# A change to a kernel

A Trainium2 kernel in Tile for eight cores. Each change is traced through the code before it is run; then its result is given, and at the end why.

## The inputs

From the reference program:

~~~python
kernel_name = 'mk_adaln_d1_jaxref_r4_d3448b'
~~~

The reference program's inputs, by name, type and shape, before any split over the cores:

~~~text
L0_attn_x: bfloat16 [2, 4096, 256]
L0_attn_f_in_proj: bfloat16 [1024, 256]
L0_attn_f_conv_w: bfloat16 [512, 1, 4]
L0_attn_f_conv_b: bfloat16 [512]
L0_attn_f_x_proj: bfloat16 [96, 512]
L0_attn_f_dt_w: bfloat16 [512, 64]
L0_attn_f_dt_b: bfloat16 [512]
L0_attn_f_A_log: bfloat16 [512, 16]
L0_attn_f_D: bfloat16 [512]
L0_attn_f_out_proj: bfloat16 [256, 512]
L0_attn_b_in_proj: bfloat16 [1024, 256]
L0_attn_b_conv_w: bfloat16 [512, 1, 4]
L0_attn_b_conv_b: bfloat16 [512]
L0_attn_b_x_proj: bfloat16 [96, 512]
L0_attn_b_dt_w: bfloat16 [512, 64]
L0_attn_b_dt_b: bfloat16 [512]
L0_attn_b_A_log: bfloat16 [512, 16]
L0_attn_b_D: bfloat16 [512]
L0_attn_b_out_proj: bfloat16 [256, 512]
L0_attn_ln_g: bfloat16 [256]
L0_attn_ln_b: bfloat16 [256]
L0_ffn_w1_w: bfloat16 [1024, 256]
L0_ffn_w1_s: bfloat16 [1024]
L0_ffn_w2_w: bfloat16 [1024, 256]
L0_ffn_w2_s: bfloat16 [1024]
L0_ffn_h1_w: bfloat16 [1024, 1024]
L0_ffn_h1_s: bfloat16 [1024]
L0_ffn_h2_w: bfloat16 [1024, 1024]
L0_ffn_h2_s: bfloat16 [1024]
L0_ffn_w3_w: bfloat16 [256, 1024]
L0_ffn_w3_s: bfloat16 [256]
L0_c: bfloat16 [2, 256]
L0_wmod: bfloat16 [256, 1536]
~~~

## The kernel

This version passes the check below.

~~~python
from concourse import mybir
import concourse.bass as bass
from concourse.kernels.custom_comms.mesh import tile_mesh_allgather_device, tile_mesh_alltoall_device
F = mybir.dt.float32
BF = mybir.dt.bfloat16
ACT = mybir.ActivationFunctionType
ALU = mybir.AluOpType
ALLC = ("core_a", "core_b", "hbm")
GROUPS = [list(range(8))]
EPS = 1e-5
NCH = 8
T = 512
def input_shard_spec():
    s = {
        "L0_attn_x": ("core_a", None, None),
        "L0_c": ("core_a", None),
        "L0_ffn_w3_w": (None, ALLC),
    }
    for n in ("w1", "w2", "h1", "h2"):
        s[f"L0_ffn_{n}_w"] = (ALLC, None)
        s[f"L0_ffn_{n}_s"] = (ALLC,)
    return s
def kernel(tc, ins, outs):
    nc = tc.nc
    V, S, G, SP = nc.vector, nc.scalar, nc.gpsimd, nc.sync
    class Counted:
        cols = 0.0
        def matmul(self, out, lhsT, rhs, **k):
            n = 1
            for d in rhs.shape[1:]:
                n *= d
            self.cols += n * rhs.shape[0] / 128
            return nc.tensor.matmul(out, lhsT, rhs, **k)
    PE = Counted()
    ins = {k: v[(slice(None),) * len(v.shape)] for k, v in ins.items()}
    out = outs[0]
    x_in = ins["L0_attn_x"][0].rearrange("(n p) m -> n p m", p=128)
    pid_sp = SP.partition_id()
    dir_sp = (pid_sp // 2) % 2
    half_sp = pid_sp % 2
    k_sp = pid_sp % 4
    pid_v = V.partition_id()
    dir_v = (pid_v // 2) % 2
    pid_a = S.partition_id()
    dir_a = (pid_a // 2) % 2
    base_a = (pid_a // 4) * 4
    from contextlib import ExitStack
    es = ExitStack()
    with es:
        pool = lambda name, bufs, **k: es.enter_context(tc.tile_pool(name=name, bufs=bufs, **k))
        cst = pool("cst", 1)
        dram = pool("dram", 1, space=bass.MemoryType.DRAM)
        dramr = pool("dramr", 2, space=bass.MemoryType.DRAM)
        w1 = pool("w1", 1)
        w2 = pool("w2", 2)
        w3 = pool("w3", 3)
        w4 = pool("w4", 4)
        wa = pool("wa", 4)
        psd = pool("psd", 2, space=bass.MemoryType.PSUM)
        psy = pool("psy", 1, space=bass.MemoryType.PSUM)
        psg = pool("psg", 3, space=bass.MemoryType.PSUM)
        def gbank(name="pg"):
            return psg.tile([128, 512], F, name=name, tag="pg")
        xin = {}
        def load_x(c):
            xt = w2.tile([128, 4, 256], BF, name="xt")
            for k in range(4):
                ti = 4 * c + k
                SP.dma_start(out=xt[:, k, :], in_=x_in[bass.ds(dir_sp * (31 - 2 * ti) + ti, 1)].rearrange("n p m -> (n p) m"))
            xin[c] = xt
        cT = cst.tile([128, 2], BF, name="cT")
        wmod = cst.tile([128, 2, 1536], BF, name="wmod")
        stg = cst.tile([128, 8, 22 * 128], BF, name="stg", tag="wall")
        sf = stg[:].rearrange("p a b -> p (a b)")
        s_ip = sf[:, 0:4096].rearrange("p (k m) -> p k m", m=256)
        s_op = sf[:, 4096:6144].rearrange("p (d h b c) -> p d h b c", d=2, h=2, b=2)
        s_xp = sf[:, 6144:7168].rearrange("p (k c) -> p k c", c=128)
        s_dw = sf[:, 7168:7680].rearrange("p (k r) -> p k r", r=64)
        s_al = sf[:, 7680:7808].rearrange("p (k r) -> p k r", r=16)
        s_cw = sf[:, 7808:7840].rearrange("p (k r) -> p k r", r=4)
        s_cb = sf[:, 7840:7848].rearrange("p (k r) -> p k r", r=1)
        s_db = sf[:, 7848:7856].rearrange("p (k r) -> p k r", r=1)
        s_D = sf[:, 7856:7864].rearrange("p (k r) -> p k r", r=1)
        W = lambda n, i: ins[f"L0_attn_{'fb'[i]}_{n}"]
        SP.dma_start(out=cT[:], in_=ins["L0_c"].rearrange("o (b p) -> p (o b)", p=128))
        for i in range(2):
            S.dma_start(out=s_ip[:, 8 * i:8 * i + 4, :], in_=W("in_proj", i)[0:512, :].rearrange("(h p) m -> p h m", p=128))
        wmod_in = ins["L0_wmod"].rearrange("(b p) e -> p b e", p=128)
        SP.dma_start(out=wmod[:, :, 0:512], in_=wmod_in[:, :, 0:512])
        for i in range(2):
            S.dma_start(out=s_cw[:, 4 * i:4 * i + 4, :], in_=W("conv_w", i).rearrange("(h p) o k -> p h (o k)", p=128))
        load_x(0)
        for i in range(2):
            SP.dma_start(out=s_al[:, 4 * i:4 * i + 4, :], in_=W("A_log", i).rearrange("(h p) r -> p h r", p=128))
        for i in range(2):
            S.dma_start(out=s_xp[0:96, 4 * i:4 * i + 4, :], in_=W("x_proj", i).rearrange("r (h c) -> r h c", c=128))
            SP.dma_start(out=s_ip[:, 8 * i + 4:8 * i + 8, :], in_=W("in_proj", i)[512:1024, :].rearrange("(h p) m -> p h m", p=128))
        for i in range(2):
            S.dma_start(out=s_cb[:, 4 * i:4 * i + 4, :], in_=W("conv_b", i).rearrange("(h p o) -> p h o", p=128, o=1))
            SP.dma_start(out=s_dw[:, 4 * i:4 * i + 4, :], in_=W("dt_w", i).rearrange("(h p) r -> p h r", p=128))
        for i in range(2):
            S.dma_start(out=s_db[:, 4 * i:4 * i + 4, :], in_=W("dt_b", i).rearrange("(h p o) -> p h o", p=128, o=1))
            SP.dma_start(out=s_D[:, 4 * i:4 * i + 4, :], in_=W("D", i).rearrange("(h p o) -> p h o", p=128, o=1))
        load_x(1)
        SP.dma_start(out=wmod[:, :, 512:1536], in_=wmod_in[:, :, 512:1536])
        for i in range(2):
            for b in range(2):
                SP.dma_start(out=s_op[:, i, :, b, :], in_=W("out_proj", i)[128 * b:128 * b + 128, :].rearrange("p (h c) -> p h c", c=256))
        M = mybir.EngineType
        es.enter_context(tc.manual_schedule(engines={M.Activation, M.PE, M.DVE, M.Pool}))
        I = cst.tile([128, 128], BF, name="I")
        IJ = cst.tile([128, 2, 128], BF, name="IJ")
        P = cst.tile([128, 128], BF, name="P")
        mask = cst.tile([128, 32], BF, name="mask")
        G.memset(IJ[:], 1.0)
        G.affine_select(out=IJ[:, 0, :], in_=IJ[:, 0, :], compare_op=ALU.is_equal, fill=0.0, base=0, pattern=[[-1, 128]], channel_multiplier=1)
        G.affine_select(out=IJ[:, 1, :], in_=IJ[:, 1, :], compare_op=ALU.is_equal, fill=0.0, base=-127, pattern=[[1, 128]], channel_multiplier=1)
        halo = cst.tile([128, 2, 3], BF, name="halo")
        G.memset(halo[:], 0.0)
        send = cst.tile([128, 8, 256], BF, name="send")
        V.memset(send[:], 0.0)
        hl = cst.tile([128, 2, 16], F, name="hl")
        V.memset(hl[:], 0.0)
        V.tensor_copy(I[:], IJ[:, 0, :])
        V.tensor_copy(P[:], IJ[:, bass.ds(dir_v, 1), :].rearrange("p a b -> p (a b)"))
        J = IJ[:, 1, :]
        V.tensor_reduce(out=mask[:], in_=IJ[:, 0, :].rearrange("p (q j) -> p j q", q=4), op=ALU.max, axis=mybir.AxisListType.X)
        wd = psd.tile([128, T, 2], F, name="pd")
        def warm_up(n):
            for _ in range(n):
                nc.tensor.matmul(wd[:, 0:256, :], I[:], send[:, 0:2, :], start=True, stop=True, skip_group_check=True)
        warm_up(15)
        half_v = pid_v % 2
        ipx = w3.tile([128, 4, 256], BF, name="ipx", tag="h")
        ipz = w3.tile([128, 2, 256], BF, name="ipz", tag="hc")
        xp = w3.tile([96, 4, 128], BF, name="xp", tag="hc")
        dw = cst.tile([128, 2, 64], BF, name="dw")
        al = cst.tile([128, 2, 16], BF, name="al")
        opw = w3.tile([128, 512], BF, name="opw", tag="hc")
        o4 = dir_v * 4 + half_v * 2
        r4 = dir_v * 4 + 2 - half_v * 2
        o8 = dir_v * 8 + half_v * 2
        r8 = dir_v * 8 + 2 - half_v * 2
        own4 = bass.ds(o4, 2)
        oth4 = bass.ds(r4, 2)
        nh = cst.tile([128, 4], F, name="nh")
        G.memset(nh[:], -0.5)
        xns = {}
        def rstd(var_ap, n, eps, name):
            ve = w2.tile([128, 4], F, name="ve_" + name)
            V.tensor_scalar_add(ve[:, 0:n], var_ap, eps)
            rs = w2.tile([128, 4], F, name="rs_" + name)
            G.tensor_tensor(rs[:, 0:n], ve[:, 0:n], nh[:, 0:n], ALU.pow)
            return rs
        def norm(c):
            xt = xin.pop(c)
            st = w2.tile([128, 4, 6], F, name="st")
            mv = w2.tile([128, 4, 2], F, name="mv")
            for k in range(4):
                V.bn_stats(st[:, k, :], xt[:, k, :])
                if k == 1:
                    yield
            for k in range(4):
                V.bn_aggr(mv[:, k, :], st[:, k, :])
            rs = rstd(mv[:, :, 1], 4, EPS, "p")
            yield
            nm = w2.tile([128, 4], F, name="nm")
            if c >= 2:
                V.scalar_tensor_tensor(nm[:], mv[:, :, 0], -1.0, rs[:], ALU.mult, ALU.mult)
            xn = xns[c] = w1.tile([128, 4, 256], BF, name="xn")
            for k in range(4):
                if c < 2:
                    V.tensor_scalar(xn[:, k, :], xt[:, k, :], mv[:, k, 0:1], rs[:, k:k + 1], ALU.subtract, ALU.mult)
                else:
                    S.activation(xn[:, k, :], xt[:, k, :], ACT.Identity, bias=nm[:, k:k + 1], scale=rs[:, k:k + 1])
            if c + 2 < NCH:
                load_x(c + 2)
            yield
        n0 = norm(0)
        next(n0)
        cwf = cst.tile([128, 16], F, name="cwf")
        cw3 = cwf[:].rearrange("p (k r) -> p k r", r=4)
        V.tensor_copy(cw3[:, 0:2], s_cw[:, own4, :])
        V.tensor_copy(cw3[:, 2:4], s_cw[:, oth4, :])
        next(n0)
        V.tensor_copy(ipx[:, 0:2], s_ip[:, bass.ds(o8, 2), :])
        V.tensor_copy(ipx[:, 2:4], s_ip[:, bass.ds(r8, 2), :])
        dg = wa.tile([128, 16, 128], BF, name="dg", tag="a")
        for tap in range(4):
            for g in range(4):
                i = 4 * g + tap
                (V if tap < 3 else G).tensor_scalar_mul(dg[:, i, :], I[:], cwf[:, i:i + 1])
        Wt = cst.tile([128, 4, 2, 512], BF, name="Wt")
        def fold_conv(tap):
            for mb in range(2):
                pw = gbank()
                warm_up(1)
                for g in range(4):
                    PE.matmul(pw[:, g * 128:(g + 1) * 128], ipx[:, g, mb * 128:(mb + 1) * 128], dg[:, g * 4 + tap, :], start=True, stop=True)
                if mb == 0:
                    V.tensor_copy(Wt[:, tap, mb, :], pw[:])
                else:
                    S.copy(Wt[:, tap, mb, :], pw[:])
        csf = cst.tile([128, 2], F, name="csf")
        S.activation(csf[:], cT[:], ACT.Silu)
        V.tensor_copy(al[:], s_al[:, own4, :])
        Aneg = cst.tile([128, 32], F, name="Aneg")
        S.activation(Aneg[:], al[:].rearrange("p a b -> p (a b)"), ACT.Exp)
        fold_conv(0)
        csp = cst.tile([128, 3, 2], BF, name="csp")
        r1 = cst.tile([128, 2], F, name="r1")
        r2 = cst.tile([128, 2], F, name="r2")
        V.tensor_copy(csp[:, 0], csf[:])
        V.tensor_sub(r1[:], csf[:], csp[:, 0])
        V.tensor_copy(csp[:, 1], r1[:])
        V.tensor_sub(r2[:], r1[:], csp[:, 1])
        V.tensor_copy(csp[:, 2], r2[:])
        modp = cst.tile([128, 4, 2], F, name="modp")
        def mods(i0):
            pm = gbank()
            for i in (i0, i0 + 1):
                v = (1, 0, 4, 3)[i]
                for mb in range(2):
                    n = 0
                    for part in range(3):
                        for kb in range(2):
                            PE.matmul(pm[:, i * 2 + mb:i * 2 + mb + 1], wmod[:, kb, v * 256 + mb * 128:v * 256 + mb * 128 + 128], csp[:, part, kb:kb + 1], start=(n == 0), stop=(n == 5))
                            n += 1
            V.tensor_copy(modp[:, i0:i0 + 2, :].rearrange("p a b -> p (a b)"), pm[:, 2 * i0:2 * i0 + 4])
            V.tensor_scalar_add(modp[:, i0:i0 + 1, :], modp[:, i0:i0 + 1, :], 1.0)
        fold_conv(1)
        mods(0)
        next(n0)
        CA, SA, CB, SB = (lambda mb, i=i: modp[:, i, mb:mb + 1] for i in range(4))
        cbf = cst.tile([128, 4], F, name="cbf")
        V.tensor_copy(cbf[:, 0:2].unsqueeze(2), s_cb[:, own4, :])
        V.tensor_copy(cbf[:, 2:4].unsqueeze(2), s_cb[:, oth4, :])
        fold_conv(2)
        fold_conv(3)
        dbDf = cst.tile([128, 2, 2], F, name="dbDf")
        Wz = cst.tile([128, 2, 256], BF, name="Wz")
        xpA = cst.tile([128, 4, 96], BF, name="xpA")
        dwT = cst.tile([64, 2, 128], BF, name="dwT")
        opT = cst.tile([128, 2, 256], BF, name="opT")
        dD = cst.tile([128, 2, 128], BF, name="dD")
        def prep_rest():
            V.tensor_copy(xp[:, 0:2], s_xp[0:96, own4, :])
            V.tensor_copy(xp[:, 2:4], s_xp[0:96, oth4, :])
            V.tensor_copy(ipz[:], s_ip[:, bass.ds(o8 + 4, 2), :])
            V.tensor_copy(dw[:], s_dw[:, own4, :])
            V.tensor_copy(dbDf[:, 0, :].unsqueeze(2), s_db[:, own4, :])
            V.tensor_copy(dbDf[:, 1, :].unsqueeze(2), s_D[:, own4, :])
            V.tensor_copy(opw[:].unsqueeze(1), s_op.rearrange("p d h b c -> p (d h) (b c)")[:, bass.ds(dir_v * 2 + half_v, 1), :])
            pw = gbank()
            for mb in range(2):
                for g in range(2):
                    PE.matmul(pw[:, mb * 256 + g * 128:mb * 256 + (g + 1) * 128], ipz[:, g, mb * 128:(mb + 1) * 128], I[:], start=True, stop=True)
            V.tensor_copy(Wz[:].rearrange("p a b -> p (a b)"), pw[:])
            pw = gbank()
            pw4 = pw[:, 0:384].rearrange("p (g c) -> p g c", g=4)
            for g in range(4):
                PE.matmul(pw4[:, g, :], xp[:, g, :], I[0:96, 0:96], start=True, stop=True)
            V.tensor_copy(xpA[:], pw4)
            pw = gbank()
            for g in range(2):
                PE.matmul(pw[0:64, g * 128:(g + 1) * 128], dw[:, g, :], I[:], start=True, stop=True)
            V.tensor_copy(dwT[:].rearrange("p a b -> p (a b)"), pw[0:64, 0:256])
            V.tensor_scalar_mul(Aneg[:], Aneg[:], -1.0)
            yield
            pw = gbank()
            for g in range(2):
                for mb in range(2):
                    PE.matmul(pw[:, g * 256 + mb * 128:g * 256 + (mb + 1) * 128], opw[:, mb * 256 + g * 128:mb * 256 + (g + 1) * 128], I[:], start=True, stop=True)
            V.tensor_copy(opT[:].rearrange("p a b -> p (a b)"), pw[:])
            for g in range(2):
                V.tensor_scalar_mul(dD[:, g, :], I[:], dbDf[:, 1, g:g + 1])
            yield
        wown = cst.tile([128, 22 * 128], BF, name="wown", tag="ev")
        wall = cst.tile([128, 8, 22 * 128], BF, name="wall")
        modb = cst.tile([128, 4, 256], F, name="modb")
        def prep_ffn():
            wn = {}
            dall = w1.tile([128, 4, 128], BF, name="dall", tag="t2")
            for n, cols in (("w1", 256), ("w2", 256), ("h1", 1024), ("h2", 1024)):
                t = (w3 if cols == 1024 else w1).tile([128, cols], BF, name=f"nat_{n}", tag={"w1": "xn2_0", "w2": "xn2_1"}.get(n, "hA"))
                SP.dma_start(out=t[:], in_=ins[f"L0_ffn_{n}_w"])
                s1 = cst.tile([128, 1], BF, name=f"s_{n}")
                SP.dma_start(out=s1[:], in_=ins[f"L0_ffn_{n}_s"].rearrange("(p o) -> p o", o=1))
                s1f = cst.tile([128, 1], F, name=f"sf_{n}")
                V.tensor_copy(s1f[:], s1[:])
                d = dall[:, len(wn), :]
                V.tensor_scalar_mul(d, I[:], s1f[:])
                wn[n] = (t, d)
            t3 = w2.tile([128, 2, 128], BF, name="nat_w3", tag="dd")
            SP.dma_start(out=t3[:], in_=ins["L0_ffn_w3_w"].rearrange("(b p) k -> p b k", p=128))
            s3 = cst.tile([128, 2], BF, name="s_w3")
            SP.dma_start(out=s3[:], in_=ins["L0_ffn_w3_s"].rearrange("(b p) -> p b", p=128))
            s3f = cst.tile([128, 2], F, name="sf_w3")
            V.tensor_copy(s3f[:], s3[:])
            d3 = w1.tile([128, 2, 128], BF, name="d_w3", tag="d2")
            for b in range(2):
                V.tensor_scalar_mul(d3[:, b, :], I[:], s3f[:, b:b + 1])
            blocks = []
            for n, nb in (("w1", 2), ("w2", 2), ("h1", 8), ("h2", 8)):
                t, d = wn[n]
                blocks += [(t[:, k * 128:(k + 1) * 128], d) for k in range(nb)]
            blocks += [(t3[:, b, :], d3[:, b, :]) for b in range(2)]
            yield
            for i0 in range(0, 22, 4):
                bl = blocks[i0:i0 + 4]
                pw = gbank()
                for i, (l, r) in enumerate(bl):
                    PE.matmul(pw[:, i * 128:(i + 1) * 128], l, r, start=True, stop=True)
                yield
                S.copy(wown[:, i0 * 128:(i0 + len(bl)) * 128], pw[:, 0:len(bl) * 128])
            mods(2)
            yield
            tile_mesh_allgather_device(tc, wall[:], wown[:], "R P F -> S P R F", replica_groups=GROUPS, stream="w")
            yield
            csb = cst.tile([128, 3, 2, 128], BF, name="csb", tag="recv4")
            V.tensor_copy(csb[:], csp[:].unsqueeze(3).broadcast_to([128, 3, 2, 128]))
            lnt = w2.tile([128, 2, 256], BF, name="lnt", tag="th")
            for i, n in enumerate(("ln_g", "ln_b")):
                SP.dma_start(out=lnt[:, i, :], in_=ins[f"L0_attn_{n}"].rearrange("(o m) -> o m", o=1).broadcast_to([128, 256]))
            def bc(v):
                pw = gbank()
                n = 0
                for part in range(3):
                    for kb in range(2):
                        PE.matmul(pw[:, 0:256], csb[:, part, kb, :], wmod[:, kb, v * 256:(v + 1) * 256], start=(n == 0), stop=(n == 5))
                        n += 1
                return pw
            def gate(pw, dst):
                sg = w1.tile([128, 256], F, name="sg", tag="t2")
                ab = w2.tile([128, 256], F, name="ab", tag="x1_0")
                V.tensor_scalar(sg[:], pw[:, 0:256], 0.0, 2.0, ALU.is_ge, ALU.mult)
                V.tensor_scalar_add(sg[:], sg[:], -1.0)
                V.tensor_mul(ab[:], sg[:], pw[:, 0:256])
                V.scalar_tensor_tensor(dst, ab[:], 0.25, sg[:], ALU.max, ALU.mult)
            ga = w1.tile([128, 256], F, name="ga", tag="d2")
            pw = bc(2)
            yield
            gate(pw, ga[:])
            pw = bc(5)
            yield
            gate(pw, modb[:, 3, :])
            yield
            V.tensor_mul(modb[:, 0, :], ga[:], lnt[:, 0, :])
            pw = bc(1)
            yield
            V.scalar_tensor_tensor(modb[:, 1, :], pw[:, 0:256], 1.0, ga[:], ALU.add, ALU.mult)
            pw = bc(0)
            yield
            V.tensor_add(modb[:, 2, :], pw[:, 0:256], lnt[:, 1, :])
            V.tensor_mul(modb[:, 2, :], modb[:, 2, :], ga[:])
            yield
            for r in range(8):
                G.tensor_mul(wall[:, r, 20 * 128:22 * 128], wall[:, r, 20 * 128:22 * 128], modb[:, 3, :])
                yield
        ch = {}
        def prologue(c):
            d = ch[c] = {}
            xn = xns.pop(c)
            hT = w1.tile([128, 2, 3 + T], BF, name="hT", tag="hT")
            S.copy(hT[:, :, 0:3], halo[:])
            pts = []
            for mb in range(2):
                pt = gbank()
                pts.append(pt)
                for k in range(4):
                    PE.matmul(pt[:, k * 128:(k + 1) * 128], xn[:, k, mb * 128:(mb + 1) * 128], P[:], start=True, stop=True)
            yield
            for mb in range(2):
                S.activation(hT[:, mb, 3:], pts[mb][:], ACT.Identity, bias=SA(mb), scale=CA(mb))
            xz = w2.tile([128, 6, T], BF, name="xz")
            xi, zs = d["xi"], d["zs"] = xz[:, 0:4, :], xz[:, 4:6, :]
            for g in range(4):
                pt = gbank()
                for tap in range(4):
                    for mb in range(2):
                        PE.matmul(pt[:], Wt[:, tap, mb, g * 128:(g + 1) * 128], hT[:, mb, tap:tap + T], start=(tap == 0 and mb == 0), stop=(tap == 3 and mb == 1), skip_group_check=True)
                    if tap == 1:
                        yield
                if g == 0:
                    S.copy(halo[:], hT[:, :, T:T + 3])
                yield
                S.activation(xz[:, g, :], pt[:], ACT.Silu if c == 0 else ACT.Identity, bias=cbf[:, g:g + 1])
            pts = []
            for g in range(2):
                pt = gbank()
                pts.append(pt)
                for mb in range(2):
                    PE.matmul(pt[:], Wz[:, mb, g * 128:(g + 1) * 128], hT[:, mb, 3:3 + T], start=(mb == 0), stop=(mb == 1))
            yield
            if c == 0:
                for g in range(2):
                    S.activation(xz[:, 4 + g, :], pts[g][:], ACT.Silu)
            else:
                for g in range(2):
                    S.copy(xz[:, 4 + g, :], pts[g][:])
                xzf = xz[:].rearrange("p a b -> p (a b)")
                S.activation(xzf, xzf, ACT.Silu)
            yield
            pt = gbank()
            for g in range(4):
                PE.matmul(pt[0:96, :], xpA[:, g, :], xi[:, g, :], start=(g == 0), stop=(g == 3))
            yield
            dcs = w1.tile([96, T], BF, name="dcs")
            (V.tensor_copy if c == 0 else S.copy)(dcs[:], pt[0:96, :])
            dc = d["dc"] = dramr.tile([16, T], BF, name="dcd")
            SP.dma_start(out=dc[:], in_=dcs[80:96, :])
            pts = []
            for g in range(2):
                pt = gbank()
                pts.append(pt)
                PE.matmul(pt[:], dwT[:, g, :], dcs[0:64, :], start=True, stop=True)
            yield
            dt = d["dt"] = w2.tile([128, 2, T], BF, name="dt")
            for g in range(2):
                S.activation(dt[:, g, :], pts[g][:], ACT.Softplus, bias=dbDf[:, 0, g:g + 1])
            pt2 = gbank()
            pb = pt2[:, 0:128].rearrange("p (b s) -> p b s", s=16)
            for b in range(8):
                for par in range(2):
                    PE.matmul(pb[64 * par:64 * par + 64, b, :], dcs[64:80, b::8], I[64:80, 64:80], start=True, stop=True)
            yield
            BT = w2.tile([128, 8, 8], BF, name="BT")
            pv = pt2[:, 0:128].rearrange("p (b pp r s) -> p b pp r s", b=8, pp=4, r=2)
            for par in range(2):
                (V.tensor_copy if c == 0 else S.copy)(BT[64 * par:64 * par + 64].rearrange("p b (pp s) -> p b pp s", pp=4), pv[64 * par:64 * par + 64, :, :, par, :])
            dgB = d["dgB"] = w2.tile([128, 8, 32, 8], BF, name="dgB")
            half_dgB = lambda E, b0: E.tensor_mul(dgB[:, b0:b0 + 4], mask[:].unsqueeze(1).unsqueeze(3).broadcast_to([128, 4, 32, 8]), BT[:, b0:b0 + 4].unsqueeze(2).broadcast_to([128, 4, 32, 8]))
            half_dgB(G, 0)
            u = w1.tile([128, 2, T], BF, name="u", tag="hT")
            for g in range(2):
                V.tensor_mul(u[:, g, :], dt[:, g, :], xi[:, g, :])
            uT = d["uT"] = w2.tile([128, 2, 8, 128], BF, name="uT")
            for g in range(2):
                pts = []
                for b0 in range(0, 8, 4):
                    pt = gbank()
                    pts.append(pt)
                    for b in range(4):
                        for par in range(2):
                            PE.matmul(pt[64 * par:64 * par + 64, b * 128:(b + 1) * 128], u[:, g, b0 + b::8], I[:], start=True, stop=True)
                if g == 0:
                    half_dgB(V if c == 0 else G, 4)
                yield
                for i, b0 in enumerate((0, 4)):
                    E = V.tensor_copy if c == 0 and g == 0 else S.copy
                    E(uT[:, g, b0:b0 + 4, :].rearrange("p a b -> p (a b)"), pts[i][:])
            yield
        recv = {}
        NP = 16 * NCH
        A_, PD_, H_, HC_, CQ_, YAC_ = {}, {}, {}, {}, {}, {}
        def idx(n):
            return n // 16, n % 8, (n // 8) % 2
        def e_cq(n):
            c, p, g = idx(n)
            t = CQ_[n] = w4.tile([128, 2, T], BF, name="Cq")
            SP.dma_start(out=t[:], in_=ch[c]["dc"][2 * p:2 * p + 2, :].unsqueeze(0).broadcast_to([128, 2, T]))
        def e_exp(n):
            c, p, g = idx(n)
            a = A_[n] = wa.tile([128, 2, T], F, name="a")
            for s in range(2):
                i = g * 16 + 2 * p + s
                S.activation(a[:, s, :], ch[c]["dt"][:, g, :], ACT.Exp, scale=Aneg[:, i:i + 1])
        def e_pd(n, warm=0):
            c, p, g = idx(n)
            par, pp = p % 2, p // 2
            uT, dgB = ch[c]["uT"], ch[c]["dgB"]
            pd = PD_[n] = psd.tile([128, T, 2], F, name="pd")
            for _ in range(warm):
                PE.matmul(pd[:, 0:256, :], I[:], Wt[:, 0, 0, :], start=True, stop=True, skip_group_check=True)
            for b in range(8):
                for q in range(2):
                    r = 64 * par + 32 * q
                    PE.matmul(pd[:, q * 256 + b:(q + 1) * 256:8, :], uT[r:r + 32, g, b, :], dgB[r:r + 32, b, :, 2 * pp:2 * pp + 2], start=True, stop=True, skip_group_check=True)
        def e_scan(n):
            c, p, g = idx(n)
            h = H_[n] = w3.tile([128, 2, T], BF, name="h")
            a, pd = A_.pop(n), PD_.pop(n)
            for s in range(2):
                V.tensor_tensor_scan(h[:, s, :], a[:, s, :], pd[:, :, s], hl[:, g, 2 * p + s:2 * p + s + 1], ALU.mult, ALU.add)
        def e_hc(n):
            c, p, g = idx(n)
            h = H_.pop(n)
            hc = HC_[n] = w3.tile([128, 2, T], BF, name="hc")
            G.tensor_mul(hc[:], h[:], CQ_.pop(n)[:])
            if c + 1 < NCH:
                G.tensor_copy(hl[:, g, 2 * p:2 * p + 2], h[:, :, T - 1])
        def e_yac(n):
            c, p, g = idx(n)
            if p == 0:
                YAC_[c, g] = psy.tile([128, T], F, name="yac")
                PE.matmul(YAC_[c, g][:], dD[:, g, :], ch[c]["xi"][:, g, :], start=True, stop=False, skip_group_check=True)
            hc = HC_.pop(n)
            for s in range(2):
                PE.matmul(YAC_[c, g][:], I[:], hc[:, s, :], start=False, stop=(p == 7 and s == 1), skip_group_check=True)
        def post(c):
            zs = ch[c]["zs"]
            yg = w1.tile([128, 2, T], BF, name="yg")
            for g in range(2):
                V.tensor_mul(yg[:, g, :], YAC_[c, g][:], zs[:, g, :])
                yield
            snd = send
            for k in range(0, 4, 2):
                po = gbank()
                for kk in range(2):
                    for g in range(2):
                        PE.matmul(po[:, kk * 256:(kk + 1) * 256], yg[:, g, (k + kk) * 128:(k + kk + 1) * 128], opT[:, g, :], start=(g == 0), stop=(g == 1))
                yield
                for kk in range(2):
                    slot = base_a + (k + kk) + dir_a * (3 - 2 * (k + kk))
                    S.copy(snd[:, bass.ds(slot, 1), :].rearrange("p a b -> p (a b)"), po[:, kk * 256:(kk + 1) * 256])
            yield
            rv = recv[c] = cst.tile([128, 8, 256], BF, name=f"recv{c}", tag=f"recv{c if c < 5 else 8 - c}")
            tile_mesh_alltoall_device(tc, rv[:], snd[:], replica_groups=GROUPS)
            yield
        def ffn(c):
            js = (c, NCH - 1 - c)
            x1s, xn2s, pfs, xos, ths = [], [], [], [], []
            mixd = {}
            def mixX(ji):
                xo = xos[ji]
                st = w1.tile([128, 6], F, name="st2")
                mv = w2.tile([128, 2], F, name="mv2")
                V.bn_stats(st[:], xo[:])
                V.bn_aggr(mv[:], st[:])
                rs = rstd(mv[:, 1:2], 1, EPS, "x")
                t3 = w1.tile([128, 256], F, name="t3", tag="t2")
                t2 = w2.tile([128, 256], F, name="t2", tag="t2")
                G.tensor_add(t3[:], xo[:], modb[:, 2, :])
                G.tensor_scalar(t2[:], xo[:], mv[:, 0:1], rs[:, 0:1], ALU.subtract, ALU.mult)
                G.tensor_mul(t2[:], t2[:], modb[:, 1, :])
                G.tensor_add(t2[:], t2[:], t3[:])
                mixd[ji] = t2
            def mixA(ji):
                th = ths[ji]
                st = w1.tile([128, 6], F, name="st4")
                mv = w2.tile([128, 2], F, name="mv4")
                dd = w2.tile([128, 256], BF, name="dd")
                V.tensor_add(dd[:], th[:, 0:256], th[:, 256:512])
                V.bn_stats(st[:], dd[:])
                V.bn_aggr(mv[:], st[:])
                mixd[ji] = (dd, mv, rstd(mv[:, 1:2], 1, 16 * EPS, "d"), mixd[ji])
            def mixB(ji):
                dd, mv, rs, t2 = mixd[ji]
                d2 = w1.tile([128, 256], F, name="d2")
                V.scalar_tensor_tensor(d2[:], dd[:], mv[:, 0:1], modb[:, 0, :], ALU.subtract, ALU.mult)
                x1 = w2.tile([128, 256], F, name="x1", tag=f"x1_{ji}")
                V.scalar_tensor_tensor(x1[:], d2[:], rs[:, 0:1], t2[:], ALU.mult, ALU.add)
                x1s.append(x1)
                st3 = w2.tile([128, 6], F, name="st3")
                mv3 = w2.tile([128, 2], F, name="mv3")
                V.bn_stats(st3[:], x1[:])
                V.bn_aggr(mv3[:], st3[:])
                mixd[ji] = (mv3, rstd(mv3[:, 1:2], 1, EPS, "f"))
            def mixC(ji):
                mv3, rs3 = mixd[ji]
                xn2 = w1.tile([128, 256], BF, name="xn2", tag=f"xn2_{ji}")
                V.tensor_scalar(xn2[:], x1s[ji][:], mv3[:, 0:1], rs3[:, 0:1], ALU.subtract, ALU.mult)
                xn2s.append(xn2)
            for ji, j in enumerate(js):
                xo = w2.tile([128, 256], BF, name="xo")
                xos.append(xo)
                SP.dma_start(out=xo[:], in_=x_in[bass.ds(k_sp + 4 * j, 1)].rearrange("n p m -> (n p) m"))
            yield
            for ji in range(2):
                mixX(ji)
                yield
            for ji, j in enumerate(js):
                pf = gbank()
                pfs.append(pf)
                rf, rb = recv[j], recv[NCH - 1 - j]
                for hh, (r_, M, sl) in enumerate(((rf, I[:], (0, 1, 4, 5)), (rb, J, (2, 3, 6, 7)))):
                    for n, s_ in enumerate(sl):
                        PE.matmul(pf[:, hh * 256:(hh + 1) * 256], M, r_[:, s_, :], start=(n == 0), stop=(n == 3))
                if ji == 0:
                    yield
            for ji in range(2):
                th = w2.tile([128, 512], BF, name="th")
                ths.append(th)
                S.activation(th[:], pfs[ji][:], ACT.Tanh, scale=0.5)
                if ji == 0:
                    yield
            mixA(0)
            yield
            mixA(1)
            yield
            mixB(0)
            yield
            mixB(1)
            yield
            mixC(0)
            mixC(1)
            pt = gbank()
            for mb in range(2):
                for ji in range(2):
                    PE.matmul(pt[:, mb * 256 + ji * 128:mb * 256 + (ji + 1) * 128], xn2s[ji][:, mb * 128:(mb + 1) * 128], I[:], start=True, stop=True)
            yield
            h2 = w1.tile([128, 2, 256], BF, name="h2")
            for mb in range(2):
                V.tensor_scalar(h2[:, mb, :], pt[:, mb * 256:(mb + 1) * 256], CB(mb), SB(mb), ALU.mult, ALU.add)
            yield
            flat = lambda t, o: t[:, o:o + 2, :].rearrange("p a b -> p (a b)")
            hA = w3.tile([128, 8, 256], BF, name="hA", tag="hA")
            def l1(o, base):
                pt = gbank()
                for oo in range(2):
                    for k in range(2):
                        PE.matmul(pt[:, oo * 256:(oo + 1) * 256], wall[:, o + oo, (base + k) * 128:(base + k + 1) * 128], h2[:, k, :], start=(k == 0), stop=(k == 1))
                return pt
            if tail:
                for o in range(0, 8, 2):
                    pa, pb = l1(o, 0), l1(o, 2)
                    S.activation(flat(hA, o), pa[:], ACT.Silu)
                    V.tensor_mul(flat(hA, o), flat(hA, o), pb[:])
                    yield
            else:
                for o in range(0, 8, 4):
                    pts = [l1(o, 0), l1(o + 2, 0)]
                    yield
                    for i in range(2):
                        S.copy(flat(hA, o + 2 * i), pts[i][:])
                hAf = hA[:].rearrange("p a b -> p (a b)")
                S.activation(hAf, hAf, ACT.Silu)
                for o in range(0, 8, 4):
                    pts = [l1(o, 2), l1(o + 2, 2)]
                    yield
                    for i in range(2):
                        V.tensor_mul(flat(hA, o + 2 * i), flat(hA, o + 2 * i), pts[i][:])
                yield
            for base in (4, 12):
                hB = w3.tile([128, 8, 256], BF, name="hB", tag="hA")
                for o in range(0, 8, 2):
                    pt = gbank()
                    for oo in range(2):
                        if oo and not tail:
                            yield
                        for k in range(8):
                            PE.matmul(pt[:, oo * 256:(oo + 1) * 256], wall[:, o + oo, (base + k) * 128:(base + k + 1) * 128], hA[:, k, :], start=(k == 0), stop=(k == 7), skip_group_check=True)
                    if tail:
                        S.activation(flat(hB, o), pt[:], ACT.Gelu)
                        yield
                    else:
                        yield
                        S.copy(flat(hB, o), pt[:])
                if not tail:
                    hBf = hB[:].rearrange("p a b -> p (a b)")
                    S.activation(hBf, hBf, ACT.Gelu)
                    yield
                hA = hB
            y = w1.tile([128, 2, 256], BF, name="y")
            pt = gbank()
            for ji in range(2):
                if ji and not tail:
                    yield
                for k in range(8):
                    PE.matmul(pt[:, ji * 256:(ji + 1) * 256], hA[:, k, ji * 128:(ji + 1) * 128], wall[:, k, 20 * 128:22 * 128], start=(k == 0), stop=(k == 7), skip_group_check=True)
            yield
            for ji in range(2):
                V.tensor_add(y[:, ji, :], pt[:, ji * 256:(ji + 1) * 256], x1s[ji][:])
            yield
            ev = cst.tile([128, 8, 512], BF, name="ev", tag="ev")
            tile_mesh_allgather_device(tc, ev[:], y[:].rearrange("p a b -> p (a b)"), "R P F -> S P R F", replica_groups=GROUPS, stream="y")
            yield
            for b in range(2):
                for ji, j in enumerate(js):
                    SP.dma_start(out=out[b, 512 * j:512 * (j + 1), :].rearrange("(k p) m -> p k m", p=128), in_=ev[:, 4 * b:4 * b + 4, ji * 256:(ji + 1) * 256])
            yield
        def run(g):
            for _ in g:
                pass
        NORM = [-7, -5, -3]
        PRO = [-1, 0, 1, 2, 3, 4, 5, 6, 7, 8, 9, 10, 11, 12, 13, 14, 15]
        POST = [-6.5, 1.5, 2, 3, 4, 5]
        FFN = [1, 3, 6, 7, 8, 9, 10, 11, 12, 13, 13.5, 14, 15, 16, 17.5, 18.5, 20, 21, 22, 23, 24, 25, 26, 27, 28, 30, 31, 32, 33, 33, 34, 35, 35, 36, 38, 39, 40.5, 41, 47]
        FFN6 = [1, 3, 6, 7, 8, 9, 10, 11, 12, 13, 13.5, 14, 15, 16, 17.5, 18.5, 20, 20, 21, 21, 22, 23, 23, 24, 25, 27, 27, 28, 28, 29, 29, 30, 30, 31, 32, 32, 32, 32, 40]
        FFN7 = [1, 3, 6, 7, 8, 9, 10, 11, 12, 13, 13.5]
        PREP = [3, 5, 6, 8, 10, 13, 14, 15, 24, 26, 27, 28, 30, 31, 32, 35] + [64 + x for x in (1, 2, 3, 4, 5, 6, 7, 8, 9)]
        sched = {}
        tail = []
        def plan(g, base, slots):
            for x in slots:
                sched.setdefault(base + x, []).append(g)
        p0 = prologue(0)
        next(p0)
        pr = prep_rest()
        next(pr)
        warm_up(2)
        next(p0)
        next(p0)
        next(pr)
        run(norm(1))
        for _ in range(13):
            next(p0)
        plan(p0, 1, [0])
        for c in range(NCH):
            base = 16 * c
            if c > 0:
                plan(post(c - 1), base, POST)
            if c + 1 < NCH:
                plan(prologue(c + 1), base, PRO if c else [0] + PRO[1:])
            if c + 2 < NCH:
                plan(norm(c + 2), base + 16, NORM)
            if c >= 5:
                f6 = ffn(c - 1)
                plan(f6, base, FFN if c < 6 else FFN6 if c < 7 else FFN7)
        plan(prep_ffn(), 0, PREP)
        fin = post(NCH - 1)
        plan(fin, NP, POST[:1])
        f7 = ffn(NCH - 1)
        plan(f7, NP, [-5])
        for n in range(3):
            e_cq(n)
        e_exp(0)
        e_exp(1)
        e_exp(2)
        e_pd(0)
        for i in range(NP):
            for g_ in sched.pop(i - 0.5, []):
                next(g_, None)
            warm = max(0, min(2, round((2150 - PE.cols) / 512))) if i else 0
            if i + 1 < NP:
                e_pd(i + 1, warm)
            PE.cols = 0.0
            if i >= 2:
                e_yac(i - 2)
            e_scan(i)
            e_hc(i)
            if i + 3 < NP:
                e_cq(i + 3)
            for g_ in sched.pop(i, []):
                next(g_, None)
            if i + 3 < NP:
                e_exp(i + 3)
        e_yac(NP - 2)
        e_yac(NP - 1)
        def adv(g_, k):
            for _ in range(k):
                next(g_, None)
        run(fin)
        tail.append(True)
        rest = [g_ for k in sorted(sched) for g_ in sched[k] if g_ is not fin and g_ is not f6]
        for g_ in rest[:-1]:
            next(g_, None)
        adv(f7, 2)
        adv(f6, 4 + 2)
        adv(rest[-1], 1)
        adv(f7, 6)
        adv(f6, 2 + 4)
        adv(f7, 2)
        adv(f6, 3)
        run(f7)
        run(f6)
~~~

## The check

Each version is built for the chip and then run in the instruction-level simulator with its race detector on. The run must end, and the outputs must be finite and agree with the reference within bounds. A version can fail by a data race, a semaphore race, a deadlock, NaN or inf, wrong values, a read of memory that it has not written, or a refusal by the build. The simulator fills memory that was never written with NaN and refuses most reads of bytes that still belong to an earlier tile. Tile gives a tile its slot at its first write; tiles of one tag take their slots in the order in which the code first writes them, while other ready work may be reordered; a deadlock over slots is found when the kernel is built.

## Change 1, to the kernel above

~~~diff
--- before.py
+++ after.py
@@ -183,13 +183,13 @@
         V.tensor_copy(cw3[:, 0:2], s_cw[:, own4, :])
         V.tensor_copy(cw3[:, 2:4], s_cw[:, oth4, :])
         next(n0)
-        V.tensor_copy(ipx[:, 0:2], s_ip[:, bass.ds(o8, 2), :])
-        V.tensor_copy(ipx[:, 2:4], s_ip[:, bass.ds(r8, 2), :])
         dg = wa.tile([128, 16, 128], BF, name="dg", tag="a")
         for tap in range(4):
             for g in range(4):
                 i = 4 * g + tap
                 (V if tap < 3 else G).tensor_scalar_mul(dg[:, i, :], I[:], cwf[:, i:i + 1])
+        V.tensor_copy(ipx[:, 0:2], s_ip[:, bass.ds(o8, 2), :])
+        V.tensor_copy(ipx[:, 2:4], s_ip[:, bass.ds(r8, 2), :])
         Wt = cst.tile([128, 4, 2, 512], BF, name="Wt")
         def fold_conv(tap):
             for mb in range(2):
@@ -520,46 +520,57 @@
         def ffn(c):
             js = (c, NCH - 1 - c)
             x1s, xn2s, pfs, xos, ths = [], [], [], [], []
-            mixd = {}
+            mixd, mixs, dds = {}, {}, {}
             def mixX(ji):
-                xo = xos[ji]
-                st = w1.tile([128, 6], F, name="st2")
-                mv = w2.tile([128, 2], F, name="mv2")
-                V.bn_stats(st[:], xo[:])
-                V.bn_aggr(mv[:], st[:])
-                rs = rstd(mv[:, 1:2], 1, EPS, "x")
+                if ji == 0:
+                    st = w2.tile([128, 2, 6], F, name="st2")
+                    mv = w2.tile([128, 2, 2], F, name="mv2")
+                    nm = w2.tile([128, 2], F, name="nm2")
+                    for b in range(2):
+                        V.bn_stats(st[:, b, :], xos[b][:])
+                    for b in range(2):
+                        V.bn_aggr(mv[:, b, :], st[:, b, :])
+                    rs = rstd(mv[:, :, 1], 2, EPS, "x")
+                    V.scalar_tensor_tensor(nm[:], mv[:, :, 0], -1.0, rs[:, 0:2], ALU.mult, ALU.mult)
+                    for b in range(2):
+                        mixd[b] = w2.tile([128, 256], F, name="t2", tag="t2")
+                        S.activation(mixd[b][:], xos[b][:], ACT.Identity, bias=nm[:, b:b + 1], scale=rs[:, b:b + 1])
+                t2 = mixd[ji]
                 t3 = w1.tile([128, 256], F, name="t3", tag="t2")
-                t2 = w2.tile([128, 256], F, name="t2", tag="t2")
-                G.tensor_add(t3[:], xo[:], modb[:, 2, :])
-                G.tensor_scalar(t2[:], xo[:], mv[:, 0:1], rs[:, 0:1], ALU.subtract, ALU.mult)
+                G.tensor_add(t3[:], xos[ji][:], modb[:, 2, :])
                 G.tensor_mul(t2[:], t2[:], modb[:, 1, :])
                 G.tensor_add(t2[:], t2[:], t3[:])
-                mixd[ji] = t2
             def mixA(ji):
                 th = ths[ji]
+                if ji == 0:
+                    mixs["mv"] = w2.tile([128, 2, 2], F, name="mv4")
+                mv = mixs["mv"]
                 st = w1.tile([128, 6], F, name="st4")
-                mv = w2.tile([128, 2], F, name="mv4")
-                dd = w2.tile([128, 256], BF, name="dd")
+                dd = dds[ji] = w2.tile([128, 256], BF, name="dd")
                 V.tensor_add(dd[:], th[:, 0:256], th[:, 256:512])
                 V.bn_stats(st[:], dd[:])
-                V.bn_aggr(mv[:], st[:])
-                mixd[ji] = (dd, mv, rstd(mv[:, 1:2], 1, 16 * EPS, "d"), mixd[ji])
+                V.bn_aggr(mv[:, ji, :], st[:])
+                if ji == 1:
+                    mixs["rs"] = rstd(mv[:, :, 1], 2, 16 * EPS, "d")
             def mixB(ji):
-                dd, mv, rs, t2 = mixd[ji]
+                t2, mv, rs = mixd[ji], mixs["mv"], mixs["rs"]
                 d2 = w1.tile([128, 256], F, name="d2")
-                V.scalar_tensor_tensor(d2[:], dd[:], mv[:, 0:1], modb[:, 0, :], ALU.subtract, ALU.mult)
+                V.scalar_tensor_tensor(d2[:], dds[ji][:], mv[:, ji, 0:1], modb[:, 0, :], ALU.subtract, ALU.mult)
                 x1 = w2.tile([128, 256], F, name="x1", tag=f"x1_{ji}")
-                V.scalar_tensor_tensor(x1[:], d2[:], rs[:, 0:1], t2[:], ALU.mult, ALU.add)
+                V.scalar_tensor_tensor(x1[:], d2[:], rs[:, ji:ji + 1], t2[:], ALU.mult, ALU.add)
                 x1s.append(x1)
+                if ji == 0:
+                    mixs["mv3"] = w2.tile([128, 2, 2], F, name="mv3")
+                mv3 = mixs["mv3"]
                 st3 = w2.tile([128, 6], F, name="st3")
-                mv3 = w2.tile([128, 2], F, name="mv3")
                 V.bn_stats(st3[:], x1[:])
-                V.bn_aggr(mv3[:], st3[:])
-                mixd[ji] = (mv3, rstd(mv3[:, 1:2], 1, EPS, "f"))
+                V.bn_aggr(mv3[:, ji, :], st3[:])
+                if ji == 1:
+                    mixs["rs3"] = rstd(mv3[:, :, 1], 2, EPS, "f")
             def mixC(ji):
-                mv3, rs3 = mixd[ji]
+                mv3, rs3 = mixs["mv3"], mixs["rs3"]
                 xn2 = w1.tile([128, 256], BF, name="xn2", tag=f"xn2_{ji}")
-                V.tensor_scalar(xn2[:], x1s[ji][:], mv3[:, 0:1], rs3[:, 0:1], ALU.subtract, ALU.mult)
+                V.tensor_scalar(xn2[:], x1s[ji][:], mv3[:, ji, 0:1], rs3[:, ji:ji + 1], ALU.subtract, ALU.mult)
                 xn2s.append(xn2)
             for ji, j in enumerate(js):
                 xo = w2.tile([128, 256], BF, name="xo")
@@ -675,8 +686,8 @@
         NORM = [-7, -5, -3]
         PRO = [-1, 0, 1, 2, 3, 4, 5, 6, 7, 8, 9, 10, 11, 12, 13, 14, 15]
         POST = [-6.5, 1.5, 2, 3, 4, 5]
-        FFN = [1, 3, 6, 7, 8, 9, 10, 11, 12, 13, 13.5, 14, 15, 16, 17.5, 18.5, 20, 21, 22, 23, 24, 25, 26, 27, 28, 30, 31, 32, 33, 33, 34, 35, 35, 36, 38, 39, 40.5, 41, 47]
-        FFN6 = [1, 3, 6, 7, 8, 9, 10, 11, 12, 13, 13.5, 14, 15, 16, 17.5, 18.5, 20, 20, 21, 21, 22, 23, 23, 24, 25, 27, 27, 28, 28, 29, 29, 30, 30, 31, 32, 32, 32, 32, 40]
+        FFN = [1, 3, 6, 7, 8, 9, 10, 11, 12, 13, 13.5, 20, 22, 25, 26.5, 27.5, 28, 29, 30, 31, 31, 32, 32, 33, 33, 34, 35, 36, 37, 38, 39, 40, 41, 41, 42, 43, 44.5, 45, 47]
+        FFN6 = [1, 3, 6, 7, 8, 9, 10, 11, 12, 13, 13.5, 14, 15, 16, 17.5, 18.5, 19, 20, 21, 21, 22, 23, 23, 24, 25, 26, 27, 27, 28, 29, 29, 30, 31, 31, 32, 32, 32, 32, 40]
         FFN7 = [1, 3, 6, 7, 8, 9, 10, 11, 12, 13, 13.5]
         PREP = [3, 5, 6, 8, 10, 13, 14, 15, 24, 26, 27, 28, 30, 31, 32, 35] + [64 + x for x in (1, 2, 3, 4, 5, 6, 7, 8, 9)]
         sched = {}
~~~

### Trace

1. The diff, hunk by hunk.
   - Setup: the two copies into `ipx` move below the `dg` loop. Tags: `ipx` in w3 "h", `dg` in wa "a".
   - `mixX`: both statistics are batched into [128,2,*] tiles at ji 0. Both `t2` tiles (w2 "t2", two slots) are now written first by `S.activation`; GpSimd then reads them.
   - `mixA`, `mixB`, `mixC`: shared `mv4` and `mv3`, and one `rstd` per pair, computed at ji 1. `st3` stays in w2.
   - `FFN`: every entry from the 12th on moves later, except the last (47). It drives ffn(4) at base 80.
   - `FFN6`: a few entries move. It drives ffn(5) at base 96.

2. The `ipx` move. Its writes are still ahead of `fold_conv(0)`, the first reader, in the order written. `dg` reads `cwf` and `I`, both written earlier. `ipx` and `dg` use separate tags. Closed.

3. Who writes `mixd[1]` before `mixX(1)` reads it? The ji 0 call loops `for b in range(2)` and writes both tiles. `xos` holds both tiles, since step #1 of ffn loads both before its yield. `bias=nm[:, b:b + 1]` is [128,1] fp32 and `scale=rs[:, b:b + 1]` is [128,1]. That is the ACTIVATE `func(scale*in+bias)` form with per-partition operands, which the Trainium skill's ScalarE page gives. x·rs − mean·rs equals the old (x − mean)·rs.

4. The batched `rstd`: `mv[:, :, 1]` is [128,2] with step 2, and `ve[:, 0:2]` matches it. In `mixA`, `bn_aggr` writes column ji, and `rs` is formed at ji 1 after both columns. `mixB(0)` runs after `mixA(1)`, so `mixs["rs"]` exists. `mixC` runs after `mixB(1)`, so `rs3` exists. All entries are written before being read; the values hold.

5. Does the new `t2` lifetime run into a slot? "t2" in w2 has two slots. ffn(c) takes both at #2 and reads them last in `mixB` at #8 and #9. For ffn(5) and ffn(6) the #2 comes 16 iterations after the previous ffn's; ffn(7)'s comes after the loop. `t3` in w1 "t2" is released by GpSimd's own add. No cycle here.

6. The schedule lists require counting ffn's resumptions with `tail` empty. #1 loads, #2–3 mixX, #4 pf, #5 pf and th, #6–7 mixA, #8–9 mixB, #10 mixC, #11 h2, #12–16 layer one. Each `base` pass takes eight resumptions for four `o` values plus one for Gelu: #17–25 and #26–34. Then #35 and #36 are the y matmuls, #37 the two `V.tensor_add` into `y`, #38 the gather, #39 the output. The new FFN has 39 entries: 11, then 5, 9, 9 and 5. The count fits.

7. `x1` slots: `x1 = w2.tile(..., tag=f"x1_{ji}")`, two slots per ji. It is written at #8 or #9 and read last at #37 by `x1s[ji][:]`.
   - ffn(4): `x1_0` written at 80+11=91; adds at new FFN entry 37 = 44.5, that is 124.5.
   - ffn(5): written at 96+11=107; adds at FFN6 entry 36 = 32 (`tail` is set by then), that is 128, after the loop.
   - ffn(6): FFN7 entry 8 is 11, so the first write comes at 112+11=123.
   At 123 both slots of `x1_0` are held by ffn(4) and ffn(5).

8. Does the earlier list have the same overlap? Its entry 37 was 40.5, so ffn(4)'s adds ran at 120.5, ahead of 123. The new 44.5 puts them behind. The write of ffn(6)'s `x1_0` at 123 and the freeing `V.tensor_add` at 124.5 are both Vector instructions, and `tc.manual_schedule(engines={... M.DVE ...})` covers Vector, so the order written is the order kept. The write at 123 waits for an instruction behind it on the same queue. `x1_1` is the same: write at 124, release at 124.5.

9. The `hA` tag in w3 has three slots, shared by `hA` and both `hB` of each ffn. First writes with the new lists:
   - f4 hA: #13, 80+22=102.
   - f4 first hB: #19, 80+30=110.
   - f5 hA: #13, 96+15=111.
   - f4 second hB: #28, 80+36=116. It needs f4 hA free; its last matmul is #24 at 113, which holds.
   - f5 first hB: #19, 96+21=117. It needs a slot from f4 first hB, whose last PE read is #33 at 80+41=121; f5 hA is still being read, and f4 second hB is live.
   So `S.copy(flat(hB, o), pt[:])` at 117 waits on PE work at 121.

10. Can PE reach 121 while ScalarE is held at 117? PE's ffn(4) matmuls at 118 to 121 take `gbank()` banks from three slots, and those are emptied by later `S.copy` instructions. Scans also need `e_exp` from ScalarE, and PE's `pd` and `yac` work waits on scans. ScalarE is in the manual order too, so its later copies cannot pass the stuck one. PE stalls, hence a cycle. In the old list #33 was 35, so the read ended at 115, before 117: the old order closed this and the new one does not.

11. Other tags: `h2` (one slot) of ffn(4) is read until #15 at 106.5 by its matmuls, and ffn(5) writes it at 109.5. `xn2` is read at #10, before the next ffn's write. `xo` is freed at #3. None of these conflicts.

12. Weighing. The arithmetic in the mix functions is sound and its operands legal. The moved FFN slots create two slot cycles, `hA` at 117 across ScalarE and PE, and `x1_0` at 123 within Vector alone. The second is certain in the fixed Vector order, and such a cycle is found when the kernel is built. The forecast is a deadlock over slots, before any value is computed.

Verdict before the run: it deadlocks (chance of passing: 4 in 100).

### Result

The version deadlocked.

~~~text
concourse.bass_interp.DeadlockException: Deadlock detected!
Tile xo_6519 (needed by I-6520, InstDMACopy from kernel.py::578) is waiting for a slot of tag 'xo' (without tag= or offset=, a tile's tag is its name) of pool 'w2' (bufs=2); all of that tag's slots are held by xo_5920, xo_5922.
Tile pg_5749 (needed by I-5750, InstMatmult from kernel.py::33) is waiting for a slot of tag 'pg' (without tag= or offset=, a tile's tag is its name) of pool 'psg' (bufs=3); all of that tag's slots are held by pg_5719, pg_5730, pg_5739.
Tile Cq_5908 (needed by I-5909, InstDMACopy from kernel.py::461) is waiting for a slot of tag 'Cq' (without tag= or offset=, a tile's tag is its name) of pool 'w4' (bufs=4); all of that tag's slots are held by Cq_5638, Cq_5716, Cq_5787, Cq_5848.
If the tiles on a line above must be live at the same time, raise bufs= for their tag or give some of them another tag.
Core 0, ins I-5751, InstMatmult from kernel.py::33 deadlocked waiting for instruction I-5750, InstMatmult from kernel.py::33 to start in instruction I-5751
Core 0, ins I-5752, InstMatmult from kernel.py::33 deadlocked waiting for instruction I-5751, InstMatmult from kernel.py::33 to start in instruction I-5752
Core 0, ins I-5757, InstMatmult from kernel.py::33 deadlocked waiting for instruction I-5750, InstMatmult from concourse/kernels/
~~~

## Trying a fix

The `pg` line is the root. Recounting resumptions at 110: ffn(4) #19 (80+30) opens `pg_5719`, prologue(7) #16 opens `pg_5730` and `pg_5739`, then ffn(5) #12 (96+14) wants `pg_5749` for I-5750. At 111 the changed `FFN` has 31 twice: #20 finishes `pg_5719` with matmuls behind I-5750, and #21's `S.copy` waits for them. The prologue's two freeing copies follow that copy in ScalarE order, so no bank returns. The `xo` and `Cq` lines follow from the stall. The old 30 and 31 were #26 and #27, matmuls only, so the prologue's copies ran. `FFN` set this off; it also causes the `hA` and `x1_0` cycles of steps 9 and 8. A repair must clear all three, which the old `FFN` line does; moving only #21 would leave two.

~~~diff
--- before.py
+++ after.py
@@ -687,5 +687,5 @@
         PRO = [-1, 0, 1, 2, 3, 4, 5, 6, 7, 8, 9, 10, 11, 12, 13, 14, 15]
         POST = [-6.5, 1.5, 2, 3, 4, 5]
-        FFN = [1, 3, 6, 7, 8, 9, 10, 11, 12, 13, 13.5, 20, 22, 25, 26.5, 27.5, 28, 29, 30, 31, 31, 32, 32, 33, 33, 34, 35, 36, 37, 38, 39, 40, 41, 41, 42, 43, 44.5, 45, 47]
+        FFN = [1, 3, 6, 7, 8, 9, 10, 11, 12, 13, 13.5, 14, 15, 16, 17.5, 18.5, 20, 21, 22, 23, 24, 25, 26, 27, 28, 30, 31, 32, 33, 33, 34, 35, 35, 36, 38, 39, 40.5, 41, 47]
         FFN6 = [1, 3, 6, 7, 8, 9, 10, 11, 12, 13, 13.5, 14, 15, 16, 17.5, 18.5, 19, 20, 21, 21, 22, 23, 23, 24, 25, 26, 27, 27, 28, 29, 29, 30, 31, 31, 32, 32, 32, 32, 40]
         FFN7 = [1, 3, 6, 7, 8, 9, 10, 11, 12, 13, 13.5]
~~~

At 110 and 111 ScalarE again reaches the prologue's copies first. ffn(4)'s first `hB` is last read at 115, before 117, and its `x1_0` at 120.5, before 123. The new `FFN6` stays: #17 at 115 makes three live banks beside the ffn(4) and post(6) banks, and #28 at 123 finds a free `hA` slot. The remaining risk is the untested batched mix code, whose `t2` tiles are now written by ScalarE; its operands and lifetimes count out cleanly. Chance of passing: 88 in 100.

The patched version passed the check.

The run confirms that restoring `FFN` removes the deadlock; it was not run on a chip. The patch cures the fault, since the copies really run in another order. It gives up the later ffn(4) timing; the rest of the change stays, each hunk untested alone. Moving ffn(5) and ffn(6) entries in `FFN6` and `FFN7` later would be another repair to try; no run tested it. The `hA` and `x1_0` cycles were counted, never reported by a run.

## Why change 1 failed

Under `tc.manual_schedule`, ScalarE and PE keep the written order. A copy that waits for matmuls queued behind a bank request must not stand ahead of the copies that would free a bank for that request. The rule comes from the code and the message.

In the kernel before the change, ffn(4) ran only resumption 27 at 111; its copy came at 112. There too ffn(5) asked for a fourth bank, so the order of copies protected it.

On a chip. The build stops while the instructions are being ordered, so no program exists and nothing reaches a chip.

The trace in hindsight. Right outcome by a wrong cause: the trace blamed `hA` and `x1_0`, while the reported cycle is over `pg`. Step 12 is false in "create two slot cycles": there is also a `pg` one at 110 and 111, and it is met first. Step 11 lists other tags without `pg`; step 10 mentions the banks only at 118 to 121.

Steps 7 to 9 recount correctly; those cycles stand behind the reported one and no run showed them. The patched version has neither: ffn(4)'s adds fall at 120.5 and its first `hB` is last read at 115. Step 6's count of 39 resumptions holds.

The deadlock did not test the arithmetic of steps 3 and 4. The patched version keeps those lines and its outputs agree with the reference.

To carry over. When schedule entries of a generator kernel move, list for each changed iteration the PSUM banks still open and check that the last read of one of them precedes, on its engine, any instruction needing a matmul queued behind the next bank request.
